# Auto-correlation, multi-head attention and routed expert layers with a shared expert

A Trainium2 kernel in raw Bass, and a series of changes to it. Each change is traced through the code, then its result is given.

`correlate`, `attention` and `experts` run one after another over 64 token tiles, taken in 16 groups of four, with many buffers holding two groups by parity. `groups` runs each engine's step as a software pipeline: the steps before `lo` and from `hi` on are unrolled with an integer `g`, and the rest run in a hardware loop where `g` is a register. Inside a block, engines are ordered only by semaphores; `wait` clamps an integer count to `most`, which is `NG` (16) unless a call gives another value, and passes a register count on unchanged. `nth` gives 16 counts for each DMA of one parity up to group `g`. In `attention` the vector engine forms `x2`, which the sync engine stores to `x2_dram`; `experts` reloads it into `x2g`, adds it to `x3`, and then adds the shared and the routed expert outputs.

## The inputs

The reference program's inputs, by name, type and shape:

~~~text
x: float32 [128, 64, 128]
ctx_1024: float32 [128, 64, 128]
L0_xattn_Wq: float32 [128, 8]
L0_xattn_bq: float32 [8]
L0_xattn_Wout: float32 [128, 128]
L0_xattn_bout: float32 [128]
L0_ffn_ln1_g: float32 [128]
L0_ffn_ln1_b: float32 [128]
L0_ffn_Wqkv: float32 [128, 384]
L0_ffn_bqkv: float32 [384]
L0_ffn_Wo: float32 [128, 128]
L0_ffn_bo: float32 [128]
L0_ffn_ln2_g: float32 [128]
L0_ffn_ln2_b: float32 [128]
L0_ffn_gate_w: float32 [128, 8]
L0_ffn_W1: float32 [8, 128, 512]
L0_ffn_b1: float32 [8, 512]
L0_ffn_W2: float32 [8, 512, 128]
L0_ffn_b2: float32 [8, 128]
L0_ffn_rW1: float32 [128, 512]
L0_ffn_rb1: float32 [512]
L0_ffn_rW2: float32 [512, 128]
L0_ffn_rb2: float32 [128]
L0_ffn_coef_w: float32 [128, 2]
L0_ffn_coef_b: float32 [2]
~~~

## The kernel

This version passes the check below. Parts that the changes do not touch are left out, as marked.

~~~python
from contextlib import ExitStack
import concourse.bass as bass
from concourse import mybir
F32 = mybir.dt.float32
BF16 = mybir.dt.bfloat16
I32 = mybir.dt.int32
ALU = mybir.AluOpType
ACT = mybir.ActivationFunctionType
AX = mybir.AxisListType
P = 128
B, L, D = 128, 64, 128
NT = B * L // P
GT = 4
NG = NT // GT
GB = GT * P // L
DQ = 8
H, DH = 16, 8
E = 8
FF = 512
FC = FF // P
SLOTS = NT + E
K_TOP = 11
EPS = 1e-5
NEG = -3.0e38
W1W = FF + FC
C_G1, C_B1, C_G2, C_B2, C_BQ, C_BK, C_BV, C_RB1 = 0, 1, 2, 3, 4, 5, 6, 7
C_MQ = C_RB1 + FC
C_MK = C_MQ + 4
NCOL = C_MK + 2
def groups(eng, step, first, last, lo, hi):
    for g in range(first, lo):
        step(g, g % 2)
    with eng.Fori(0, (hi - lo) // 2) as i:
        step(i * 2 + lo, 0)
        step(i * 2 + (lo + 1), 1)
    for g in range(hi, last + 1):
        step(g, g % 2)
def valid(g, n=NG):
    return not isinstance(g, int) or 0 <= g < n
def wait(eng, sem, count, most=NG):
    if isinstance(count, int):
        count = min(count, most)
        if count <= 0:
            return
    eng.wait_ge(sem, count)
def nth(g, par, most=NG):
    if isinstance(g, int):
        g = min(g, most - 2 + par)
    return 8 * (g - par + 2)
def settle(eng, cell):
    eng.memset(cell, 0.0)
def build(nc, a, out):
    ctx = ExitStack()
    with ctx:
        def sb(name, shape, dt=F32, scope=ctx):
            return scope.enter_context(nc.sbuf_tensor(name, shape, dt))
        def sem(name):
            return ctx.enter_context(nc.semaphore(name))
        bank = [ctx.enter_context(nc.psum_tensor(f"bank{i}", [P, 512], F32)) for i in range(6)]
        pair = ctx.enter_context(nc.psum_tensor("pair", [P, 2, 512], F32))
        corr_dram = nc.dram_tensor("corr_dram", [L, 2 * L], F32, kind="Internal").ap()
        shift_dram = nc.dram_tensor("shift_dram", [1, 2 * L], F32, kind="Internal").ap()
        xs_dram = nc.dram_tensor("xs_dram", [SLOTS * P, D], F32, kind="Internal").ap()
        ys_dram = nc.dram_tensor("ys_dram", [SLOTS * P, D], F32, kind="Internal").ap()
        xt_dram = nc.dram_tensor("xt_dram", [NG, P, GT * P], F32, kind="Internal").ap()
        cols = sb("cols", [P, NCOL])
        ident = sb("ident", [P, P])
        ones = sb("ones", [P, P])
        x3 = sb("x3", [P, NT, D])
        xh2 = sb("xh2", [P, NT, D])
        logits = sb("logits", [P, NT, E + 2])
        coefb = sb("coefb", [P, 2])
        s_const = sem("s_const")
        x2_dram = nc.dram_tensor("x2_dram", [B * L, D], F32, kind="Internal").ap()
        K = dict(x2_dram=x2_dram, nc=nc, a=a, out=out, sb=sb, sem=sem, bank=bank, pair=pair, cols=cols, ident=ident,
                 ones=ones, x3=x3, xh2=xh2, xt_dram=xt_dram, logits=logits, coefb=coefb, s_const=s_const,
                 corr_dram=corr_dram, shift_dram=shift_dram, xs_dram=xs_dram, ys_dram=ys_dram)
        with ExitStack() as mid:
            vts = sb("vts", [P, NT, 2, 4], scope=mid)
            m2 = sb("m2", [P, D], scope=mid)
            cvec = sb("cvec", [P, D], scope=mid)
            wo = sb("wo", [P, D], scope=mid)
            with ExitStack() as scope:
                correlate(K, scope, vts, m2, cvec, wo)
            with ExitStack() as scope:
                attention(K, scope, vts, m2, cvec, wo)
        with ExitStack() as scope:
            experts(K, scope)
def correlate(K, scope, vts, m2, cvec, wo):
    nc, a, bank, cols, ident, ones = K["nc"], K["a"], K["bank"], K["cols"], K["ident"], K["ones"]
    s_const, sem = K["s_const"], K["sem"]
    corr_dram, shift_dram = K["corr_dram"], K["shift_dram"]
    def sb(name, shape, dt=F32):
        return K["sb"](name, shape, dt, scope)
# ... lines 95 to 117 left out
    NCONST = 7
# ... lines 119 to 121 left out
    with nc.Block() as block:
        @block.sync
        def _(sp):
            sp.dma_start(ident[:], a["ident"]).then_inc(s_const, 16)
            sp.dma_start(wq8[:], a["wq8"]).then_inc(s_const, 16)
            def load(g, par):
                if valid(g):
                    wait(sp, t_c, g - 1)
                    sp.dma_start(cin[:, par], c_src[:, bass.ds(g * GT, GT), :]).then_inc(s_c[par], 16)
                    wait(sp, d_norm, g - 1)
                    sp.dma_start(xin[:, par], x_src[:, bass.ds(g * GT, GT), :]).then_inc(s_x[par], 16)
            groups(sp, load, 0, NG - 1, 2, NG)
        @block.gpsimd
        def _(pool):
            pool.dma_start(bq8[:], a["bq8"].partition_broadcast(P)).then_inc(s_constp, 16)
            pool.dma_start(cols[:], a["cols"]).then_inc(s_constp, 16)
            pool.dma_start(sel[:], a["sel"]).then_inc(s_constp, 16)
            pool.dma_start(wout[:], a["wout_rev"]).then_inc(s_constp, 16)
            pool.dma_start(bo_bc[:], a["bo"].partition_broadcast(P)).then_inc(s_constp, 16)
            pool.dma_start(wo[:], a["wo"]).then_inc(s_constp, 16)
            pool.dma_start(K["coefb"][:], a["coef_b"].partition_broadcast(P)).then_inc(s_constp, 16)
            pool.wait_ge(d_nh, 1)
            def rstd(g, par):
                if valid(g + 1):
                    o = 1 - par
                    wait(pool, d_st, g + 2)
                    wait(pool, d_norm, g)
                    pool.tensor_tensor(ve[:, o], mv[:, o, :, 1], eps[:], ALU.add).then_inc(p_ve, 1)
                    wait(pool, p_ve, g + 2)
                    pool.tensor_tensor(rs[:, o], ve[:, o], nhalf[:], ALU.pow).then_inc(p_rs, 1)
            groups(pool, rstd, -1, NG, 2, NG - 2)
        @block.vector
        def _(dve):
            nc.vector.memset(eps[:], EPS)
            nc.vector.memset(nhalf[:], -0.5).then_inc(d_nh, 1)
            nc.vector.memset(ones[:], 1.0)
            def step(g, par):
                o = 1 - par
                if valid(g + 1):
                    wait(dve, s_x[o], nth(g + 1, o), 16 * NG)
                    wait(dve, d_st, g)
                    for t in range(GT):
                        last = nc.vector.bn_stats(st6[:, o, t], xin[:, o, t])
                    last.then_inc(d_bs, 1)
                    wait(dve, d_bs, g + 2)
                    wait(dve, d_norm, g)
                    settle(nc.vector, idle[:])
                    for t in range(GT):
                        last = nc.vector.bn_aggr(mv[:, o, t], st6[:, o, t])
                    last.then_inc(d_st, 1)
                if valid(g):
                    wait(dve, p_rs, g + 1)
                    wait(dve, t_x, g - 1)
                    for t in range(GT):
                        last = nc.vector.tensor_scalar(xn[:, par, t], xin[:, par, t], mv[:, par, t, 0:1],
                                                       rs[:, par, t:t + 1], ALU.subtract, ALU.mult)
                    last.then_inc(d_norm, 1)
                if valid(g - 1):
                    if isinstance(g, int) and g == 1:
                        dve.wait_ge(s_constp, 16 * NCONST)
                    wait(dve, t_mm, g)
                    nc.vector.tensor_tensor(
                        kq[:, :, bass.ds((g - 1) * GT, GT), :],
                        bank[4 + o][:, 0:2 * GT * DQ].rearrange("p (w t j) -> p w t j", w=2, t=GT),
                        bq8[:].unsqueeze(1).unsqueeze(1).broadcast_to([P, 2, GT, DQ]),
                        ALU.add).then_inc(d_kq, 1)
            groups(dve, step, -1, NG, 2, NG - 2)
        @block.scalar
        def _(act):
            def step(g, par):
                if valid(g):
                    wait(act, t_mm, g - 1)
                    wait(act, t_c, g + 1)
                    nc.scalar.copy(cT[:, par], bank[par][:]).then_inc(e_c, 1)
                    wait(act, t_x, g + 1)
                    nc.scalar.copy(xT[:, par], bank[2 + par][:]).then_inc(e_x, 1)
            groups(act, step, 0, NG - 1, 2, NG)
        @block.tensor
        def _(pe):
            pe.wait_ge(s_const, 32)
            pe.wait_ge(s_constp, 16 * NCONST)
            def step(g, par):
                if valid(g):
                    wait(pe, s_c[par], nth(g, par), 16 * NG)
                    wait(pe, e_c, g - 1)
                    for t in range(GT):
                        last = nc.tensor.transpose(bank[par][:, t * P:(t + 1) * P], cin[:, par, t], ident[:])
                    last.then_inc(t_c, 1)
                    wait(pe, d_norm, g + 1)
                    wait(pe, e_x, g - 1)
                    for t in range(GT):
                        last = nc.tensor.transpose(bank[2 + par][:, t * P:(t + 1) * P], xn[:, par, t], ident[:])
                    last.then_inc(t_x, 1)
                if valid(g - 1):
                    o = 1 - par
                    wait(pe, e_x, g)
                    wait(pe, d_kq, g - 2)
                    for w, src in enumerate((cT, xT)):
                        for t in range(GT):
                            c = (w * GT + t) * DQ
                            last = nc.tensor.matmul(bank[4 + o][:, c:c + DQ], src[:, o, t * P:(t + 1) * P],
                                                    wq8[:], start=True, stop=True)
                    last.then_inc(t_mm, 1)
            groups(pe, step, 0, NG, 2, NG)
# ... lines 226 to 243 left out
    with nc.Block() as block:
        @block.sync
        def _(sp):
            sp.wait_ge(m_g2, 1)
            sp.dma_start(corr_dram, g2[:].rearrange("t a s -> t (a s)")).then_inc(m_gd, 16)
            sp.wait_ge(m_gd, 16)
            sp.dma_start(gs[:], bass.AP(corr_dram.tensor, 0, [[2 * L + 1, L], [1, L]])).then_inc(m_gl, 16)
            sp.wait_ge(m_w, 1)
            sp.dma_start(shift_dram, wrow[0:1].rearrange("p a s -> p (a s)")).then_inc(m_wd, 16)
            sp.wait_ge(m_wd, 16)
            sp.wait_ge(m_z, 1)
            for i in range(2):
                sp.dma_start(circ[i * L:(i + 1) * L, i * L:(i + 1) * L],
                             bass.AP(shift_dram.tensor, 0, [[1, L], [1, L]])).then_inc(m_wl, 16)
            sp.wait_ge(m_wl, 32)
        @block.tensor
        def _(pe):
            for w in range(2):
                for blk in range(4):
                    last = nc.tensor.transpose(bank[w][:, blk * P:(blk + 1) * P],
                                               kq[:, w, 16 * blk:16 * blk + 16, :].rearrange("p t j -> p (t j)"),
                                               ident[:])
                last.then_inc(m_t, 1)
            pe.wait_ge(m_e, 2)
            n = 0
            for blk in range(4):
                for b in range(2):
                    last = nc.tensor.matmul(bank[2][0:L, 0:L], kT[:, blk, b * L:(b + 1) * L],
                                            qT[:, blk, b * L:(b + 1) * L], start=(n == 0), stop=(n == 7))
                    n += 1
            last.then_inc(m_g, 1)
            for i in range(2):
                for blk in range(4):
                    for b in range(2):
                        c = (blk * 2 + b) * L
                        last = nc.tensor.matmul(bank[3][i * L:(i + 1) * L, c:c + L], kT[:, blk, b * L:(b + 1) * L],
                                                sel[:, i], start=True, stop=True)
            last.then_inc(m_v, 1)
            pe.wait_ge(m_bv, 1)
            nc.tensor.matmul(bank[5][:, 0:D], bvb[:], wo[:], start=True, stop=True).then_inc(m_cv, 1)
            pe.wait_ge(m_gl, 16)
            nc.tensor.matmul(bank[4][:, 0:L], ones[0:L, :], gs[:], start=True, stop=True).then_inc(m_cor, 1)
            pe.wait_ge(m_wl, 32)
            nc.tensor.matmul(bank[4][:, P:2 * P], circ[:], wout[:], start=True, stop=True).then_inc(m_m2, 1)
        @block.scalar
        def _(act):
            act.wait_ge(m_t, 2)
            nc.scalar.copy(qT[:].rearrange("p b l -> p (b l)"), bank[1][:]).then_inc(m_e, 1)
            act.wait_ge(m_link, 6)
            nc.scalar.activation(ew[:], cor[:], ACT.Exp, bias=nmax[:]).then_inc(m_ex, 1)
        @block.vector
        def _(dve):
            dve.wait_ge(m_t, 1)
            nc.vector.tensor_copy(kT[:].rearrange("p b l -> p (b l)"), bank[0][:]).then_inc(m_e, 1)
            nc.vector.memset(circ[:], 0.0).then_inc(m_z, 1)
            nc.vector.tensor_scalar(bvb[:], ones[:], cols[:, C_BV:C_BV + 1], None, ALU.mult).then_inc(m_bv, 1)
            dve.wait_ge(m_g, 1)
            nc.vector.tensor_copy(g2[:], bank[2][0:L, 0:L].unsqueeze(1).broadcast_to([L, 2, L])).then_inc(m_g2, 1)
# ... lines 302 to 330 left out
def attention(K, scope, vts, m2, cvec, wo):
    nc, a, bank, pair, cols, ident = K["nc"], K["a"], K["bank"], K["pair"], K["cols"], K["ident"]
    x3, xh2, xt_dram, logits, sem, s_const = K["x3"], K["xh2"], K["xt_dram"], K["logits"], K["sem"], K["s_const"]
    def sb(name, shape, dt=F32):
        return K["sb"](name, shape, dt, scope)
# ... lines 336 to 370 left out
    idle = sb("idle", [P, 1])
    bqm = sb("bqm", [P, 6])
    x2nT = sb("x2nT", [P, 2, GT * P])
    xh2s = sb("xh2s", [P, 2, GT, D])
    lgT = sb("lgT", [E + 2, GT * P])
    zero = sb("zero", [P, GT, D])
    g0, g1 = bank[0], bank[1]
    sbank = [bank[2], bank[3]]
    cd = bank[4]
    mps = bank[5][:, 0:P // 2].bitcast(BF16)
    lps = g1[:, 0:GT * (E + 2)]
    s_c2, s_z = sem("s_c2"), sem("s_z")
    s_xi, s_xt, s_x2 = ([sem(f"{n}{i}") for i in range(2)] for n in ("s_xi", "s_xt", "s_x2"))
    x2_dst = K["x2_dram"].rearrange("(t p) d -> p t d", p=P)
    (t_a, t_b, t_q, t_k, t_v, t_o, t_b2, t_g, t_l) = (sem("t_" + n) for n in "a b q k v o b2 g l".split())
    t_s, t_m, t_st, t_pv = (sem(n) for n in ("t_s", "t_m", "t_st", "t_pv"))
    e_vtx, e_qm, e_km, e_xh, e_x2n, e_lg, e_exp, e_mt = (
        sem("e_" + n) for n in "vtx qm km xh x2n lg exp mt".split())
    (d_c, d_max, d_mhi, d_mh, d_rd, d_ctx, d_xnT, d_qb, d_vm, d_x3, d_bsb, d_stb, d_xh2, d_x2, d_bs, d_st,
     d_x1, d_lg) = (sem("d_" + n) for n in
                    "c max mhi mh rd ctx xnT qb vm x3 bsb stb xh2 x2 bs st x1 lg".split())
    p_xb, p_c, p_b, p_rsb, p_r, p_x3, p_xh2 = (sem("p_" + n) for n in "xb c b rsb r x3 xh2".split())
    NC2 = 7
    LO, HI = 4, NG - 2
    FIRST, LAST = -2, NG + 2
    x_src = a["x"].rearrange("(t p) d -> p t d", p=P)
    with nc.Block() as block:
        @block.sync
        def _(sp):
            for dst, src in ((wqk[:], a["wqk"]), (wv[:], a["wv"]), (gc[:], a["gc"]), (identb[:], a["identb"]),
                             (msel[:], a["msel"]), (dmask[:], a["dmask"])):
                sp.dma_start(dst, src).then_inc(s_c2, 16)
            sp.dma_start(bout[:], a["bout"].partition_broadcast(P)).then_inc(s_c2, 16)
            def step(g, par):
                if valid(g + 3):
                    wait(sp, d_x2, g + 2)
                    sp.dma_start(xin[:, 1 - par], x_src[:, bass.ds((g + 3) * GT, GT), :]).then_inc(s_xi[1 - par], 16)
                if valid(g + 2):
                    wait(sp, d_x2, g + 3)
                    sp.dma_start(x2_dst[:, bass.ds((g + 2) * GT, GT), :], x2[:, par]).then_inc(s_x2[par], 16)
                if valid(g - 2):
                    wait(sp, e_x2n, g - 1)
                    sp.dma_start(xt_dram[bass.ds(g - 2, 1)].rearrange("g p c -> p (g c)"),
                                 x2nT[:, par]).then_inc(s_xt[par], 16)
            groups(sp, step, -3, LAST, LO, NG - 4)
            for i in range(2):
                sp.wait_ge(s_xt[i], 8 * NG)
                sp.wait_ge(s_x2[i], 8 * NG)
            sp.wait_ge(d_c, 1)
            zdst = K["xs_dram"].rearrange("(t p) d -> p t d", p=P)
            with sp.Fori(0, SLOTS // GT) as i:
                sp.dma_start(zdst[:, bass.ds(i * GT, GT), :], zero[:]).then_inc(s_z, 16)
            sp.wait_ge(s_z, 16 * (SLOTS // GT))
        @block.gpsimd
        def _(pool):
            pool.wait_ge(s_c2, 16 * NC2)
            pool.wait_ge(d_c, 1)
            bout_bc = bout[:].unsqueeze(1).broadcast_to([P, GT, D])
            cvec_bc = cvec[:].unsqueeze(1).broadcast_to([P, GT, D])
            def step(g, par):
                o = 1 - par
                if valid(g + 2):
                    wait(pool, s_xi[par], nth(g + 2, par), 16 * NG)
                    pool.tensor_tensor(xin[:, par], xin[:, par], bout_bc, ALU.add).then_inc(p_xb, 1)
                if valid(g - 1):
                    wait(pool, d_stb, g)
                    wait(pool, d_xh2, g - 1)
                    pool.tensor_tensor(veb[:], mvb[:, :, 1], eps[:], ALU.add).then_inc(p_b, 1)
                    wait(pool, p_b, g)
                    pool.tensor_tensor(rsb[:], veb[:], nhalf[:], ALU.pow).then_inc(p_rsb, 1)
                if valid(g + 2):
# ... lines 442 to 444 left out
                    n = (g + 2) * 5
                    pool.tensor_tensor(pw[:, 0], mv[:, par, :, 1], eps[:], ALU.add).then_inc(p_c, 1)
                    wait(pool, p_c, n + 1, 5 * NG)
                    pool.tensor_tensor(rs[:, par], pw[:, 0], nhalf[:], ALU.pow).then_inc(p_c, 1)
# ... lines 449 to 452 left out
                    wait(pool, p_c, n + 4, 5 * NG)
                    pool.tensor_tensor(pw[:, 3], pw[:, 2], eps[:], ALU.add).then_inc(p_c, 1)
                    wait(pool, p_c, n + 5, 5 * NG)
                    pool.tensor_tensor(r2[:, par], pw[:, 3], nhalf[:], ALU.pow).then_inc(p_r, 1)
                    wait(pool, d_x1, g + 3)
                    pool.tensor_tensor(x3[:, bass.ds((g + 2) * GT, GT), :], x1[:, par], cvec_bc,
                                       ALU.add).then_inc(p_x3, 1)
                if valid(g - 1):
                    wait(pool, d_xh2, g)
                    pool.tensor_copy(xh2[:, bass.ds((g - 1) * GT, GT), :], xh2s[:, o]).then_inc(p_xh2, 1)
            groups(pool, step, FIRST, LAST, LO, HI)
        @block.scalar
        def _(act):
# ... lines 466 to 472 left out
            def step(g, par):
                o = 1 - par
                for t in range(GT):
                    T = g * GT + t
                    if valid(T + 1, NT):
# ... lines 478 to 480 left out
                        nc.scalar.activation(pt[:, q].rearrange("p r b c -> p (r b c)"),
                                             pair[:].rearrange("p r c -> p (r c)"), ACT.Exp).then_inc(e_exp, 1)
                    if t == 0 and valid(g + 2):
                        wait(act, t_a, g + 1)
# ... lines 485 to 497 left out
                    if t == 3 and valid(g - 2):
                        wait(act, t_b2, g - 1)
                        wait(act, t_g, g - 3)
                        wait(act, s_xt[par], nth(g - 4, par), 16 * NG)
                        nc.scalar.activation(x2nT[:, par], g1[:], ACT.Identity,
                                             bias=cols[:, C_B2:C_B2 + 1],
                                             scale=cols[:, C_G2:C_G2 + 1]).then_inc(e_x2n, 1)
                    xpose_max(T, t)
                    if t == 0 and valid(g + 1):
# ... lines 507 to 528 left out
        def _(dve):
# ... lines 530 to 565 left out
            def step(g, par):
                o = 1 - par
                for t in range(GT):
                    T = g * GT + t
                    maxima(T, t)
                    if t == 0:
                        if valid(g + 1):
                            wait(dve, t_b, g + 2)
                            wait(dve, t_v, g)
                            nc.vector.tensor_scalar(xnT[:, o], g1[:], cols[:, C_G1:C_G1 + 1],
                                                    cols[:, C_B1:C_B1 + 1], ALU.mult, ALU.add).then_inc(d_xnT, 1)
                    if t == 1 and valid(g + 1):
                        wait(dve, e_qm, g + 2)
# ... lines 579 to 584 left out
                    if t == 2 and valid(g - 1):
# ... lines 586 to 588 left out
                        nc.vector.tensor_tensor(xg, xg, g1[:].rearrange("p (t d) -> p t d", t=GT),
                                                ALU.add).then_inc(d_x3, 1)
                        wait(dve, d_x3, g)
                        settle(nc.vector, idle[:])
# ... lines 593 to 601 left out
                    if t == 0 and valid(g - 3):
                        wait(dve, t_l, g - 2)
                        nc.vector.tensor_copy(logits[:, bass.ds((g - 3) * GT, GT), :],
                                              lps.rearrange("p (t e) -> p t e", t=GT)).then_inc(d_lg, 1)
                    if t == 1 and valid(g + 1):
                        wait(dve, t_v, g + 2)
                        wait(dve, t_pv, g * GT, NT)
                        for h2 in range(2):
                            rows = slice(h2 * L, (h2 + 1) * L)
                            dst = vm[rows, o].rearrange("p b r h (c e d) -> p (b r) (h c) (e d)", c=4, e=2)
                            last = nc.vector.tensor_copy(
                                dst[:, :, 0:16:5, h2 * DH:(h2 + 1) * DH],
                                g0[rows].rearrange("p (n h d) -> p n h d", h=4, d=DH))
                        last.then_inc(d_vm, 1)
                    if t == 2 and valid(g + 2):
                        wait(dve, t_a, g + 3)
                        wait(dve, p_xb, g + 3)
                        wait(dve, d_x1, g + 1)
                        wait(dve, s_x2[par], nth(g, par))
                        nc.vector.tensor_tensor(x2[:, par], g0[:].rearrange("p (t d) -> p t d", t=GT),
                                                xin[:, par], ALU.add).then_inc(d_x2, 1)
                        wait(dve, d_x2, g + 3)
                        for i in range(GT):
                            last = nc.vector.bn_stats(st6[:, i], x2[:, par, i])
                        last.then_inc(d_bs, 1)
                        wait(dve, d_bs, g + 3)
                        wait(dve, p_r, g + 1)
                        settle(nc.vector, idle[:])
                        for i in range(GT):
                            last = nc.vector.bn_aggr(mv[:, par, i], st6[:, i])
                        last.then_inc(d_st, 1)
                    if t == 3 and valid(g - 1):
# ... lines 634 to 636 left out
                        for i in range(GT):
                            last = nc.vector.tensor_scalar(xh2s[:, o, i], x3[:, (g - 1) * GT + i, :],
                                                           mvb[:, i, 0:1], rsb[:, i:i + 1], ALU.subtract, ALU.mult)
                        last.then_inc(d_xh2, 1)
# ... lines 641 to 650 left out
        def _(pe):
# ... lines 652 to 713 left out
            def step(g, par):
                o = 1 - par
                for t in range(GT):
                    T = g * GT + t
# ... lines 718 to 721 left out
                    if t == 0 and valid(g + 1):
                        wait(pe, e_xh, g + 2)
                        wait(pe, e_x2n, g - 2)
                        for i in range(GT):
                            last = nc.tensor.transpose(g1[:, i * P:(i + 1) * P], xh[:, o, i], ident[:])
                        last.then_inc(t_b, 1)
                    if t == 1 and valid(g + 1):
                        wait(pe, d_lg, g - 2)
                        nc.tensor.matmul(g1[:], wqk[:, D:2 * D], xnT[:, o], start=True, stop=True).then_inc(t_k, 1)
                    if t == 2 and valid(g - 1):
                        wait(pe, d_ctx, g * GT, NT)
                        wait(pe, e_km, g + 2)
                        wait(pe, d_lg, g - 2)
                        for i in range(GT):
                            last = nc.tensor.matmul(g1[:, i * P:(i + 1) * P], ctxT[:, o, i * P:(i + 1) * P], wo[:],
                                                    start=True, stop=True)
                        last.then_inc(t_o, 1)
                    if t == 3 and valid(g - 2):
                        wait(pe, d_xh2, g - 1)
                        wait(pe, d_x3, g)
                        wait(pe, d_lg, g - 2)
                        for i in range(GT):
                            last = nc.tensor.transpose(g1[:, i * P:(i + 1) * P], xh2s[:, par, i], ident[:])
                        last.then_inc(t_b2, 1)
                    weighted(g, T, t, par)
                    xpose_max(T, t)
                    if t == 0 and valid(g + 1):
                        wait(pe, d_xnT, g + 2)
                        wait(pe, e_lg, g - 2)
                        nc.tensor.matmul(g0[:], wqk[:, 0:D], xnT[:, o], start=True, stop=True).then_inc(t_q, 1)
                    if t == 0 and valid(g - 3):
                        wait(pe, e_lg, g - 2)
                        wait(pe, d_xnT, g + 2)
                        for i in range(GT):
                            last = nc.tensor.matmul(lps[:, i * (E + 2):(i + 1) * (E + 2)],
                                                    lgT[:, i * P:(i + 1) * P], ident[0:E + 2, 0:E + 2],
                                                    start=True, stop=True)
                        last.then_inc(t_l, 1)
# ... lines 760 to 774 left out
                    if t == 3 and valid(g - 2):
                        wait(pe, e_x2n, g - 1)
                        wait(pe, d_x2, g + 3)
                        wait(pe, d_vm, g + 2)
                        wait(pe, e_lg, g - 2)
# ... lines 780 to 782 left out
def experts(K, scope):
# ... lines 784 to 786 left out
    def sb(name, shape, dt=F32):
        return K["sb"](name, shape, dt, scope)
# ... lines 789 to 800 left out
    NW = 9
    with ExitStack() as rt:
        def rb(name, shape, dt=F32):
            return K["sb"](name, shape, dt, rt)
# ... lines 805 to 825 left out
        def per_tile(v):
            return v[:].unsqueeze(2).broadcast_to([P, NT, E])
        with nc.Block() as block:
            @block.sync
            def _(sp):
                for dst, src in ((prio[:], a["prio"].partition_broadcast(P)), (triu[:], a["triu"]),
                                 (oneb[:], a["oneb"]), (jrow[:], a["jrow"])):
                    sp.dma_start(dst, src).then_inc(s_r, 16)
                for dst, src in ((rw1[:], a["rw1"]), (rw2[:], a["rw2"]), (rb2[:], a["rb2"].partition_broadcast(P)),
                                 (b2[:], a["b2"]), (one[:], a["one"]), (w1[:, 0:4], a["w1"][:, 0:4]),
                                 (w2[:, 0:4], a["w2"][:, 0:4]), (w1[:, 4:8], a["w1"][:, 4:8]),
                                 (w2[:, 4:8], a["w2"][:, 4:8])):
                    sp.dma_start(dst, src).then_inc(s_w, 16)
            @block.scalar
            def _(act):
                act.wait_ge(r_e, 1)
                nc.scalar.activation(ex[:].rearrange("p t e -> p (t e)"), dif[:].rearrange("p t e -> p (t e)"),
                                     ACT.Exp).then_inc(r_ec, 1)
                act.wait_ge(r_e, 2)
                nc.scalar.activation(ec[:].rearrange("p t e -> p (t e)"), cl[:].rearrange("p t e -> p (t e)"),
                                     ACT.Exp).then_inc(r_ec, 1)
            @block.tensor
            def _(pe):
                pe.wait_ge(s_r, 64)
                pe.wait_ge(r_oh, 1)
                pe.wait_ge(r_cum, 1)
                nc.tensor.matmul(bank[0][:], triu[:], ohb[:].rearrange("p t e -> p (t e)"), start=True, stop=False)
                nc.tensor.matmul(bank[0][:], oneb[:], cumb[:, 0:NT].rearrange("p t e -> p (t e)"),
                                 start=False, stop=True)
                nc.tensor.matmul(bank[1][:, 0:E], oneb[:], cumb[:, NT], start=True, stop=True).then_inc(r_rank, 1)
            @block.vector
            def _(dve):
# ... lines 858 to 901 left out
                while k < E:
                    nc.vector.tensor_copy(small[:, i + 1, 0:k], small[:, i, 0:k])
                    link(nc.vector.tensor_tensor(small[:, i + 1, k:E], small[:, i, k:E], small[:, i, 0:E - k], ALU.add))
                    k, i = 2 * k, i + 1
                end = small[:, i]
                link(nc.vector.tensor_tensor(small[:, i + 1], end, small[:, 0], ALU.subtract))
                link(nc.vector.tensor_scalar(small[:, i + 2], small[:, i + 1], float(P), None, ALU.mult))
                link(nc.vector.tensor_tensor(cmp[:], jrow[:].unsqueeze(2).broadcast_to([1, SLOTS, E]),
                                             end[0:1].unsqueeze(1).broadcast_to([1, SLOTS, E]), ALU.is_ge))
                link(nc.vector.tensor_reduce(er[:], cmp[:], AX.X, ALU.add))
                link(nc.vector.tensor_scalar(eid[:], er[:], float(E - 1), None, ALU.min))
                link(nc.vector.tensor_tensor(tmp[:], bank[0][:].rearrange("p (t e) -> p t e", e=E),
                                             small[:, i + 2].unsqueeze(1).broadcast_to([P, NT, E]), ALU.add))
                link(nc.vector.tensor_tensor(tmp[:], tmp[:], oh[:], ALU.mult))
                link(nc.vector.tensor_reduce(r1[:], tmp[:], AX.X, ALU.add))
                nc.vector.tensor_copy(slot[:], r1[:]).then_inc(d_idx, 1)
                dve.wait_ge(d_idx, 1)
    hs = sb("hs", [P, 2, FC, GT * P])
    x2g = sb("x2g", [P, 2, GT, D])
    x2_v = K["x2_dram"].rearrange("(t p) d -> p t d", p=P)
    f_a = sem("f_a")
    tmp2 = sb("tmp2", [P, GT, D])
    xg = sb("xg", [P, 2, GT * P])
    xsl = sb("xsl", [P, 2, 2, D])
    xsT = sb("xsT", [P, 2, 2 * P])
    w1b = sb("w1b", [P, 2, W1W])
    hT = sb("hT", [P, 2, FC, P])
    ysb = sb("ysb", [P, 2, 2, D])
    gb = sb("gb", [P, 2, GT, D])
    rbank = bank[2]
    xbank = bank[3]
    s_sc = sem("s_sc")
    s_xr = [sem(f"s_xr{i}") for i in range(2)]
    s_xs, s_ys, s_g, s_out, s_xg = ([sem(f"{n}{i}") for i in range(2)] for n in "s_xs s_ys s_g s_out s_xg".split())
    f_l1, f_ge, f_l2, f_r, f_x3, f_fin = (sem("f_" + n) for n in "l1 ge l2 r x3 fin".split())
    x_tr, x_xt, x_w1, x_l1, x_ge, x_l2, x_y = (sem("x_" + n) for n in "tr xt w1 l1 ge l2 y".split())
    HALF = NG // 2
    NU = SLOTS // 2
    out_v = out.rearrange("(t p) d -> p t d", p=P)
    xs_v = xs_dram.rearrange("(t p) d -> p t d", p=P)
    ys_v = ys_dram.rearrange("(t p) d -> p t d", p=P)
    with nc.Block() as block:
        @block.sync
        def _(sp):
            sp.wait_ge(s_sc, 16 * NT)
            def step(u, par):
                if valid(u, NU):
                    wait(sp, x_tr, u - 1, NU)
                    sp.dma_start(xsl[:, par], xs_v[:, bass.ds(u * 2, 2), :]).then_inc(s_xs[par], 16)
                if valid(u - 2, NU):
                    wait(sp, x_y, 2 * (u - 1), SLOTS)
                    sp.dma_start(ys_v[:, bass.ds((u - 2) * 2, 2), :], ysb[:, par]).then_inc(s_ys[par], 16)
            groups(sp, step, 0, NU + 1, 2, NU)
            def store(g, par):
                wait(sp, f_fin, g + 1)
                sp.dma_start(out_v[:, bass.ds(g * GT, GT), :], gb[:, par]).then_inc(s_out[par], 16)
            groups(sp, store, 0, NG - 1, 2, NG)
            for i in range(2):
                sp.wait_ge(s_ys[i], 8 * NU)
                sp.wait_ge(s_out[i], 8 * NG)
        @block.gpsimd
        def _(pool):
            for T in range(NT):
                pool.indirect_dma_start(xs_dram, bass.IndirectOffsetOnAxis(ap=slot[:, T:T + 1], axis=0),
                                        xh2[:, T], None).then_inc(s_sc, 16)
            pool.wait_ge(s_sc, 16 * NT)
            for i in range(2):
                pool.wait_ge(s_ys[i], 8 * NU)
            for T in range(NT):
                g = T // GT
                if T % GT == 0:
                    wait(pool, s_out[g % 2], nth(g - 2, g % 2), 16 * NG)
                pool.indirect_dma_start(gb[:, g % 2, T % GT], None, ys_dram,
                                        bass.IndirectOffsetOnAxis(ap=slot[:, T:T + 1], axis=0)).then_inc(s_g[g % 2], 16)
        @block.scalar
        def _(act):
            def load(g, par):
                wait(act, f_l1, FC * (g - 1), FC * NG)
                act.dma_start(xg[:, par], xt_dram[bass.ds(g, 1)].rearrange("g p c -> p (g c)")).then_inc(s_xg[par], 16)
                wait(act, f_a, g - 1)
                act.dma_start(x2g[:, par], x2_v[:, bass.ds(g * GT, GT), :]).then_inc(s_xr[par], 16)
            def shared(lo, hi):
                load(lo, lo % 2)
                def step(g, par):
                    if not isinstance(g, int) or g + 1 < hi:
                        load(g + 1, 1 - par)
                    for j in range(FC):
                        wait(act, f_l2, g - 1)
                        wait(act, f_l1, FC * g + j + 1, FC * NG)
                        nc.scalar.activation(hs[:, par, j], bank[j % 2][:], ACT.Gelu,
                                             bias=cols[:, C_RB1 + j:C_RB1 + j + 1]).then_inc(f_ge, 1)
                groups(act, step, lo, hi - 1, lo + 2, hi - 2)
            shared(0, HALF)
            def step(u, par):
                for k in range(2):
                    v = u * 2 + k
                    wait(act, x_l1, v + 1, SLOTS)
                    wait(act, x_l2, v - 1, SLOTS)
                    for j in range(FC):
                        last = nc.scalar.activation(hT[:, k, j], pair[:, k, j * P:(j + 1) * P], ACT.Gelu,
                                                    bias=w1b[:, k, FF + j:FF + j + 1])
                    last.then_inc(x_ge, 1)
            groups(act, step, 0, NU - 1, 2, NU)
            shared(HALF, NG)
        @block.vector
        def _(dve):
            rb2_bc = rb2[:].unsqueeze(1).broadcast_to([P, GT, D])
            dve.wait_ge(s_w, 16 * NW)
            def shared(g, par):
                rows = x3[:, bass.ds(g * GT, GT), :]
                wait(dve, s_xr[par], nth(g, par))
                nc.vector.tensor_tensor(rows, rows, x2g[:, par], ALU.add).then_inc(f_a, 1)
                wait(dve, f_l2, g + 1)
                wait(dve, f_x3, g)
                nc.vector.tensor_tensor(tmp2[:], rbank[:].rearrange("p (t d) -> p t d", t=GT), rb2_bc,
                                        ALU.add).then_inc(f_r, 1)
                wait(dve, f_r, g + 1)
                wait(dve, f_a, g + 1)
                for i in range(GT):
                    T = g * GT + i
                    last = nc.vector.scalar_tensor_tensor(x3[:, T, :], tmp2[:, i], c1[:, bass.ds(T, 1)],
                                                          x3[:, T, :], ALU.mult, ALU.add)
                last.then_inc(f_x3, 1)
            def final(g, par):
                wait(dve, s_g[par], GT * nth(g, par), 16 * NT)
                wait(dve, f_x3, g + 1)
                for i in range(GT):
                    T = g * GT + i
                    last = nc.vector.scalar_tensor_tensor(gb[:, par, i], gb[:, par, i], c0g[:, bass.ds(T, 1)],
                                                          x3[:, T, :], ALU.mult, ALU.add)
                last.then_inc(f_fin, 1)
            groups(dve, shared, 0, HALF - 1, 0, HALF)
            def spread(u, par):
                wait(dve, x_tr, u + 1, NU)
                wait(dve, x_l1, 2 * (u - 1), SLOTS)
                nc.vector.tensor_scalar(xsT[:, par], xbank[:, 0:2 * P], cols[:, C_G2:C_G2 + 1],
                                        cols[:, C_B2:C_B2 + 1], ALU.mult, ALU.add).then_inc(x_xt, 1)
            def rows_out(v, pair_of_v, par, k):
                wait(dve, x_l2, v + 1, SLOTS)
                if k == 0:
                    wait(dve, s_ys[par], nth(pair_of_v - 2, par, NU), 16 * NU)
                nc.vector.tensor_copy(ysb[:, par, k], bank[4 + k][:, 0:D]).then_inc(x_y, 1)
            def step(u, par):
                if valid(u, NU):
                    spread(u, par)
                for k in range(2):
                    v = u * 2 + k
                    if valid(u, NU):
                        wait(dve, x_ge, v - 1, SLOTS)
                        e = dve.value_load(eid[0:1, bass.ds(v, 1)], min_val=0, max_val=E - 1)
                        nc.vector.tensor_copy(w1b[:, k], w1[:, e, :]).then_inc(x_w1, 1)
                    if valid(v - 1, SLOTS):
                        rows_out(v - 1, u - 1 + k, par if k else 1 - par, 1 - k)
            groups(dve, step, 0, NU, 2, NU)
            def tail(g, par):
                shared(g, par)
                final(g - HALF, par)
            groups(dve, tail, HALF, NG - 1, HALF, NG)
            groups(dve, final, HALF, NG - 1, HALF, NG)
        @block.tensor
        def _(pe):
            pe.wait_ge(s_w, 16 * NW)
            def shared(lo, hi):
                def step(g, par):
                    if not isinstance(g, int) or g < hi:
                        wait(pe, s_xg[par], nth(g, par), 16 * NG)
                        for j in range(FC):
                            wait(pe, f_ge, FC * g + j - 1, FC * NG)
                            nc.tensor.matmul(bank[j % 2][:], rw1[:, j * P:(j + 1) * P],
                                             xg[:, par],
                                             start=True, stop=True).then_inc(f_l1, 1)
                    if not isinstance(g, int) or g > lo:
                        wait(pe, f_ge, FC * g, FC * NG)
                        wait(pe, f_r, g - 1)
                        for i in range(GT):
                            for j in range(FC):
                                last = nc.tensor.matmul(rbank[:, i * P:(i + 1) * P],
                                                        hs[:, 1 - par, j, i * P:(i + 1) * P], rw2[:, j],
                                                        start=(j == 0), stop=(j == FC - 1))
                        last.then_inc(f_l2, 1)
                groups(pe, step, lo, hi, lo + 2, hi)
            shared(0, HALF)
            def turn(u, par):
                wait(pe, s_xs[par], nth(u, par, NU), 16 * NU)
                wait(pe, x_xt, u, NU)
                for k in range(2):
                    last = nc.tensor.transpose(xbank[:, k * P:(k + 1) * P], xsl[:, par, k], ident[:])
                last.then_inc(x_tr, 1)
            def layer2(v, k):
# ... lines 1091 to 1094 left out
                for j in range(FC):
                    nc.tensor.matmul(y, hT[:, k, j], w2[:, e, j * D:(j + 1) * D], start=(j == 0), stop=False)
                nc.tensor.matmul(y, one[0:1, :], b2[0:1, bass.ds(e * D, D)], start=False, stop=True).then_inc(x_l2, 1)
            def step(u, par):
                if isinstance(u, int) and u == 0:
# ... lines 1100 to 1117 left out
_OUT = ((B, L, D), "float32")
# ... lines 1119 to 1176 left out
def kernel(**inputs):
# ... lines 1178 to 1182 left out
    aps = {n: nc.dram_tensor(f"in_{n}", v.shape, mybir.dt.from_np(v.dtype), kind="ExternalInput").ap()
           for n, v in arrays.items()}
    out = nc.dram_tensor("out_0", (B * L, D), F32, kind="ExternalOutput").ap()
# ... lines 1186 to 1189 left out
~~~

## The check

Each version is built for the chip and then run in the instruction-level simulator with its race detector on. The run must end, and the outputs must be finite and agree with the reference within bounds. A version can fail by a data race (a PSUM bank conflict among them), a semaphore race, a deadlock, NaN or inf, wrong values, a read of memory that it has not written, or a refusal by the build. The simulator fills memory that was never written with NaN and refuses most reads of bytes that still belong to an earlier tile.

## Change 1, to the kernel above

~~~diff
--- before.py
+++ after.py
@@ -1030,7 +1030,7 @@
                     last = nc.vector.scalar_tensor_tensor(gb[:, par, i], gb[:, par, i], c0g[:, bass.ds(T, 1)],
                                                           x3[:, T, :], ALU.mult, ALU.add)
                 last.then_inc(f_fin, 1)
-            groups(dve, shared, 0, HALF - 1, 0, HALF)
+            groups(dve, shared, 0, HALF - 1, 2, HALF)
             def spread(u, par):
                 wait(dve, x_tr, u + 1, NU)
                 wait(dve, x_l1, 2 * (u - 1), SLOTS)
@@ -1056,7 +1056,7 @@
             def tail(g, par):
                 shared(g, par)
                 final(g - HALF, par)
-            groups(dve, tail, HALF, NG - 1, HALF, NG)
+            groups(dve, tail, HALF, NG - 1, HALF + 2, NG)
             groups(dve, final, HALF, NG - 1, HALF, NG)
         @block.tensor
         def _(pe):
~~~

The vector engine's `shared` and `tail` loops in `experts` now run their first two groups as unrolled Python steps, with the rest left in the hardware loop. Two things are to be checked: whether the unrolled `tail` steps wait on `s_xr[par]` for the count that their own `x2g` load brings, and whether `final` in those steps waits on `s_g[par]` for every gather into `gb[:, par]`.

`load` adds 16 to `s_xr[par]` per group, and `nth(g, par)` is `8 * (g - par + 2)`. With `HALF` equal to 8, the new call runs `tail` with the integers 8 and 9. The loads of groups 0, 2, 4, 6 and 8 bring `s_xr[0]` to 80, and `nth(8, 0)` is 80. The line `wait(dve, s_xr[par], nth(g, par))` gives no `most`, so `wait` clamps this integer to `NG`, 16.

Group 0 supplied that 16 long ago. The largest `s_xr[0]` count the vector engine has waited for is group 6's 64, a register count in the hardware loop. Group 8's add can therefore read `x2g[:, 0]` while the scalar queue's DMA is still writing it, and `wait(dve, f_l2, g + 1)` stands after the add.

In `final`, `g - HALF` is 0 and 1. `GT * nth(g, par)` is 64, below the cap of 1024, and equals four gathers of 16. That place holds; the read of `x2g` is a data race.

Verdict: it fails with a data race.

Result: the version failed with a data race.

~~~text
RaceCondition: Single-core race (core 0)
READ(x2g) without proper synchronization with prior op WRITE(x2g) that updates s_xr0 to 80, but this READ only waited on s_xr0 >= 64. The prior op is SDMA packets on HWDGE queue of Activation (qActDynamicHW) engines 0,1,2,3,4,5,6,7,8,9,10,11,12,13,14,15 (#17 on engine 0).
Prior Instruction I-5782 : ACT DMACopy wait:S[f_a]>=7 out=[dt.float32@x2g_set:[[1024, 128], [128, 4], [1, 128]]] in=[dt.float32@x2_dram_set+524288:[[128, 128], [16384, 4], [1, 128]]] queue=qActDynamicHW mode=Copy oob_is_err=True cce_op=AluOpType.bypass single_packet=False ant_dge_precooked=True  update:S[s_xr0]+=16
[cut]
~~~

## Change 2, to the kernel above

~~~diff
--- before.py
+++ after.py
@@ -71,8 +71,7 @@
         logits = sb("logits", [P, NT, E + 2])
         coefb = sb("coefb", [P, 2])
         s_const = sem("s_const")
-        x2_dram = nc.dram_tensor("x2_dram", [B * L, D], F32, kind="Internal").ap()
-        K = dict(x2_dram=x2_dram, nc=nc, a=a, out=out, sb=sb, sem=sem, bank=bank, pair=pair, cols=cols, ident=ident,
+        K = dict(nc=nc, a=a, out=out, sb=sb, sem=sem, bank=bank, pair=pair, cols=cols, ident=ident,
                  ones=ones, x3=x3, xh2=xh2, xt_dram=xt_dram, logits=logits, coefb=coefb, s_const=s_const,
                  corr_dram=corr_dram, shift_dram=shift_dram, xs_dram=xs_dram, ys_dram=ys_dram)
         with ExitStack() as mid:
@@ -380,8 +379,7 @@
     mps = bank[5][:, 0:P // 2].bitcast(BF16)
     lps = g1[:, 0:GT * (E + 2)]
     s_c2, s_z = sem("s_c2"), sem("s_z")
-    s_xi, s_xt, s_x2 = ([sem(f"{n}{i}") for i in range(2)] for n in ("s_xi", "s_xt", "s_x2"))
-    x2_dst = K["x2_dram"].rearrange("(t p) d -> p t d", p=P)
+    s_xi, s_xt = ([sem(f"{n}{i}") for i in range(2)] for n in ("s_xi", "s_xt"))
     (t_a, t_b, t_q, t_k, t_v, t_o, t_b2, t_g, t_l) = (sem("t_" + n) for n in "a b q k v o b2 g l".split())
     t_s, t_m, t_st, t_pv = (sem(n) for n in ("t_s", "t_m", "t_st", "t_pv"))
     e_vtx, e_qm, e_km, e_xh, e_x2n, e_lg, e_exp, e_mt = (
@@ -405,9 +403,6 @@
                 if valid(g + 3):
                     wait(sp, d_x2, g + 2)
                     sp.dma_start(xin[:, 1 - par], x_src[:, bass.ds((g + 3) * GT, GT), :]).then_inc(s_xi[1 - par], 16)
-                if valid(g + 2):
-                    wait(sp, d_x2, g + 3)
-                    sp.dma_start(x2_dst[:, bass.ds((g + 2) * GT, GT), :], x2[:, par]).then_inc(s_x2[par], 16)
                 if valid(g - 2):
                     wait(sp, e_x2n, g - 1)
                     sp.dma_start(xt_dram[bass.ds(g - 2, 1)].rearrange("g p c -> p (g c)"),
@@ -415,7 +410,6 @@
             groups(sp, step, -3, LAST, LO, NG - 4)
             for i in range(2):
                 sp.wait_ge(s_xt[i], 8 * NG)
-                sp.wait_ge(s_x2[i], 8 * NG)
             sp.wait_ge(d_c, 1)
             zdst = K["xs_dram"].rearrange("(t p) d -> p t d", p=P)
             with sp.Fori(0, SLOTS // GT) as i:
@@ -617,7 +611,6 @@
                         wait(dve, t_a, g + 3)
                         wait(dve, p_xb, g + 3)
                         wait(dve, d_x1, g + 1)
-                        wait(dve, s_x2[par], nth(g, par))
                         nc.vector.tensor_tensor(x2[:, par], g0[:].rearrange("p (t d) -> p t d", t=GT),
                                                 xin[:, par], ALU.add).then_inc(d_x2, 1)
                         wait(dve, d_x2, g + 3)
@@ -739,7 +732,6 @@
                     if t == 3 and valid(g - 2):
                         wait(pe, d_xh2, g - 1)
                         wait(pe, d_x3, g)
-                        wait(pe, d_lg, g - 2)
                         for i in range(GT):
                             last = nc.tensor.transpose(g1[:, i * P:(i + 1) * P], xh2s[:, par, i], ident[:])
                         last.then_inc(t_b2, 1)
@@ -917,9 +909,6 @@
                 nc.vector.tensor_copy(slot[:], r1[:]).then_inc(d_idx, 1)
                 dve.wait_ge(d_idx, 1)
     hs = sb("hs", [P, 2, FC, GT * P])
-    x2g = sb("x2g", [P, 2, GT, D])
-    x2_v = K["x2_dram"].rearrange("(t p) d -> p t d", p=P)
-    f_a = sem("f_a")
     tmp2 = sb("tmp2", [P, GT, D])
     xg = sb("xg", [P, 2, GT * P])
     xsl = sb("xsl", [P, 2, 2, D])
@@ -931,7 +920,6 @@
     rbank = bank[2]
     xbank = bank[3]
     s_sc = sem("s_sc")
-    s_xr = [sem(f"s_xr{i}") for i in range(2)]
     s_xs, s_ys, s_g, s_out, s_xg = ([sem(f"{n}{i}") for i in range(2)] for n in "s_xs s_ys s_g s_out s_xg".split())
     f_l1, f_ge, f_l2, f_r, f_x3, f_fin = (sem("f_" + n) for n in "l1 ge l2 r x3 fin".split())
     x_tr, x_xt, x_w1, x_l1, x_ge, x_l2, x_y = (sem("x_" + n) for n in "tr xt w1 l1 ge l2 y".split())
@@ -978,8 +966,6 @@
             def load(g, par):
                 wait(act, f_l1, FC * (g - 1), FC * NG)
                 act.dma_start(xg[:, par], xt_dram[bass.ds(g, 1)].rearrange("g p c -> p (g c)")).then_inc(s_xg[par], 16)
-                wait(act, f_a, g - 1)
-                act.dma_start(x2g[:, par], x2_v[:, bass.ds(g * GT, GT), :]).then_inc(s_xr[par], 16)
             def shared(lo, hi):
                 load(lo, lo % 2)
                 def step(g, par):
@@ -1007,16 +993,12 @@
         def _(dve):
             rb2_bc = rb2[:].unsqueeze(1).broadcast_to([P, GT, D])
             dve.wait_ge(s_w, 16 * NW)
-            def shared(g, par):
-                rows = x3[:, bass.ds(g * GT, GT), :]
-                wait(dve, s_xr[par], nth(g, par))
-                nc.vector.tensor_tensor(rows, rows, x2g[:, par], ALU.add).then_inc(f_a, 1)
+            def shared(g):
                 wait(dve, f_l2, g + 1)
                 wait(dve, f_x3, g)
                 nc.vector.tensor_tensor(tmp2[:], rbank[:].rearrange("p (t d) -> p t d", t=GT), rb2_bc,
                                         ALU.add).then_inc(f_r, 1)
                 wait(dve, f_r, g + 1)
-                wait(dve, f_a, g + 1)
                 for i in range(GT):
                     T = g * GT + i
                     last = nc.vector.scalar_tensor_tensor(x3[:, T, :], tmp2[:, i], c1[:, bass.ds(T, 1)],
@@ -1030,7 +1012,7 @@
                     last = nc.vector.scalar_tensor_tensor(gb[:, par, i], gb[:, par, i], c0g[:, bass.ds(T, 1)],
                                                           x3[:, T, :], ALU.mult, ALU.add)
                 last.then_inc(f_fin, 1)
-            groups(dve, shared, 0, HALF - 1, 0, HALF)
+            groups(dve, lambda g, par: shared(g), 0, HALF - 1, 0, HALF)
             def spread(u, par):
                 wait(dve, x_tr, u + 1, NU)
                 wait(dve, x_l1, 2 * (u - 1), SLOTS)
@@ -1054,7 +1036,7 @@
                         rows_out(v - 1, u - 1 + k, par if k else 1 - par, 1 - k)
             groups(dve, step, 0, NU, 2, NU)
             def tail(g, par):
-                shared(g, par)
+                shared(g)
                 final(g - HALF, par)
             groups(dve, tail, HALF, NG - 1, HALF, NG)
             groups(dve, final, HALF, NG - 1, HALF, NG)
~~~

The change removes the `x2_dram` round trip with its `x2g` add, and also the `d_lg` wait before the `t == 3` transposes into `g1`. Two things are to be checked: whether `x3` holds every residual term without `x2g`, and whether in every step, the last ones included, another wait orders the read of `lps` into `logits` before those transposes.

`x2` is `g0` plus `xin`, the input with `bout` added. The deleted `x2g` add put it into `x3`, and no other write to `x3` is changed, so every output row loses that addend.

`lps` lies in `g1`, bank 1. In step `g` the vector engine copies group `g - 3` out of `lps` at `t == 0`, and the tensor engine transposes group `g - 2` into `g1` at `t == 3`, after `d_xh2` reaches `g - 1` and `d_x3` reaches `g`. Up to step 16, count `g` of `d_x3` is fired at `t == 2` of the same vector step, behind the copy on a FIFO queue.

In step 17 `wait` clamps the `d_x3` count to 16. Step 16 already fired `d_x3` 16 at `t == 2` and `d_xh2` 16 at `t == 3`, both ahead of step 17's copy of group 14. The transposes of group 15 can thus write bank 1 while it is read, which the Trainium skill's PSUM page calls a collision. This race stops the run in `attention`, before the missing addend could show in the outputs.

Verdict: it fails with a data race.

Result: the version failed with a data race.

~~~text
PsumBankConflict: PSUM bank conflict (core 0): DVE READ(bank1) and the earlier PE WRITE(bank1) both use PSUM bank 1, partitions 0-31, and nothing orders them: the earlier instruction is PE instruction #4302 and engine DVE is only synchronized with PE instructions through #4298. Two engines may not access one 2048-byte PSUM bank within the same 32-partition quadrant at the same time, reads included and whether or not their bytes overlap (here partitions 0-127 on PE and 0-127 on DVE): the bank is one single-ported RAM per partition and the hardware does not arbitrate. On trn2 the NEFF runs to completion and NRT reports TRAINIUM_NC_ERROR_TYPE_PSUM_COLLISION (NRT_EXEC_COMPLETED_WITH_ERR, code 1004), a colliding read can return corrupted data and a colliding Activation or DVE write is mostly dropped; measured for every pairing of a PE write, an Activation read or write and a DVE read or write in one block, clean across quadrants and across banks. Order the two with a semaphore wait, or put them on different banks. (neuron-cc's scheduler fences such pairs, in a pass concourse does not run; Tile serializes the accesses to each PSUM bank.)
[cut]
~~~

## Change 3, to the kernel above

~~~diff
--- before.py
+++ after.py
@@ -71,8 +71,7 @@
         logits = sb("logits", [P, NT, E + 2])
         coefb = sb("coefb", [P, 2])
         s_const = sem("s_const")
-        x2_dram = nc.dram_tensor("x2_dram", [B * L, D], F32, kind="Internal").ap()
-        K = dict(x2_dram=x2_dram, nc=nc, a=a, out=out, sb=sb, sem=sem, bank=bank, pair=pair, cols=cols, ident=ident,
+        K = dict(nc=nc, a=a, out=out, sb=sb, sem=sem, bank=bank, pair=pair, cols=cols, ident=ident,
                  ones=ones, x3=x3, xh2=xh2, xt_dram=xt_dram, logits=logits, coefb=coefb, s_const=s_const,
                  corr_dram=corr_dram, shift_dram=shift_dram, xs_dram=xs_dram, ys_dram=ys_dram)
         with ExitStack() as mid:
@@ -380,8 +379,7 @@
     mps = bank[5][:, 0:P // 2].bitcast(BF16)
     lps = g1[:, 0:GT * (E + 2)]
     s_c2, s_z = sem("s_c2"), sem("s_z")
-    s_xi, s_xt, s_x2 = ([sem(f"{n}{i}") for i in range(2)] for n in ("s_xi", "s_xt", "s_x2"))
-    x2_dst = K["x2_dram"].rearrange("(t p) d -> p t d", p=P)
+    s_xi, s_xt = ([sem(f"{n}{i}") for i in range(2)] for n in ("s_xi", "s_xt"))
     (t_a, t_b, t_q, t_k, t_v, t_o, t_b2, t_g, t_l) = (sem("t_" + n) for n in "a b q k v o b2 g l".split())
     t_s, t_m, t_st, t_pv = (sem(n) for n in ("t_s", "t_m", "t_st", "t_pv"))
     e_vtx, e_qm, e_km, e_xh, e_x2n, e_lg, e_exp, e_mt = (
@@ -405,9 +403,6 @@
                 if valid(g + 3):
                     wait(sp, d_x2, g + 2)
                     sp.dma_start(xin[:, 1 - par], x_src[:, bass.ds((g + 3) * GT, GT), :]).then_inc(s_xi[1 - par], 16)
-                if valid(g + 2):
-                    wait(sp, d_x2, g + 3)
-                    sp.dma_start(x2_dst[:, bass.ds((g + 2) * GT, GT), :], x2[:, par]).then_inc(s_x2[par], 16)
                 if valid(g - 2):
                     wait(sp, e_x2n, g - 1)
                     sp.dma_start(xt_dram[bass.ds(g - 2, 1)].rearrange("g p c -> p (g c)"),
@@ -415,7 +410,6 @@
             groups(sp, step, -3, LAST, LO, NG - 4)
             for i in range(2):
                 sp.wait_ge(s_xt[i], 8 * NG)
-                sp.wait_ge(s_x2[i], 8 * NG)
             sp.wait_ge(d_c, 1)
             zdst = K["xs_dram"].rearrange("(t p) d -> p t d", p=P)
             with sp.Fori(0, SLOTS // GT) as i:
@@ -617,7 +611,6 @@
                         wait(dve, t_a, g + 3)
                         wait(dve, p_xb, g + 3)
                         wait(dve, d_x1, g + 1)
-                        wait(dve, s_x2[par], nth(g, par))
                         nc.vector.tensor_tensor(x2[:, par], g0[:].rearrange("p (t d) -> p t d", t=GT),
                                                 xin[:, par], ALU.add).then_inc(d_x2, 1)
                         wait(dve, d_x2, g + 3)
@@ -917,9 +910,6 @@
                 nc.vector.tensor_copy(slot[:], r1[:]).then_inc(d_idx, 1)
                 dve.wait_ge(d_idx, 1)
     hs = sb("hs", [P, 2, FC, GT * P])
-    x2g = sb("x2g", [P, 2, GT, D])
-    x2_v = K["x2_dram"].rearrange("(t p) d -> p t d", p=P)
-    f_a = sem("f_a")
     tmp2 = sb("tmp2", [P, GT, D])
     xg = sb("xg", [P, 2, GT * P])
     xsl = sb("xsl", [P, 2, 2, D])
@@ -931,7 +921,6 @@
     rbank = bank[2]
     xbank = bank[3]
     s_sc = sem("s_sc")
-    s_xr = [sem(f"s_xr{i}") for i in range(2)]
     s_xs, s_ys, s_g, s_out, s_xg = ([sem(f"{n}{i}") for i in range(2)] for n in "s_xs s_ys s_g s_out s_xg".split())
     f_l1, f_ge, f_l2, f_r, f_x3, f_fin = (sem("f_" + n) for n in "l1 ge l2 r x3 fin".split())
     x_tr, x_xt, x_w1, x_l1, x_ge, x_l2, x_y = (sem("x_" + n) for n in "tr xt w1 l1 ge l2 y".split())
@@ -978,8 +967,6 @@
             def load(g, par):
                 wait(act, f_l1, FC * (g - 1), FC * NG)
                 act.dma_start(xg[:, par], xt_dram[bass.ds(g, 1)].rearrange("g p c -> p (g c)")).then_inc(s_xg[par], 16)
-                wait(act, f_a, g - 1)
-                act.dma_start(x2g[:, par], x2_v[:, bass.ds(g * GT, GT), :]).then_inc(s_xr[par], 16)
             def shared(lo, hi):
                 load(lo, lo % 2)
                 def step(g, par):
@@ -1007,16 +994,12 @@
         def _(dve):
             rb2_bc = rb2[:].unsqueeze(1).broadcast_to([P, GT, D])
             dve.wait_ge(s_w, 16 * NW)
-            def shared(g, par):
-                rows = x3[:, bass.ds(g * GT, GT), :]
-                wait(dve, s_xr[par], nth(g, par))
-                nc.vector.tensor_tensor(rows, rows, x2g[:, par], ALU.add).then_inc(f_a, 1)
+            def shared(g):
                 wait(dve, f_l2, g + 1)
                 wait(dve, f_x3, g)
                 nc.vector.tensor_tensor(tmp2[:], rbank[:].rearrange("p (t d) -> p t d", t=GT), rb2_bc,
                                         ALU.add).then_inc(f_r, 1)
                 wait(dve, f_r, g + 1)
-                wait(dve, f_a, g + 1)
                 for i in range(GT):
                     T = g * GT + i
                     last = nc.vector.scalar_tensor_tensor(x3[:, T, :], tmp2[:, i], c1[:, bass.ds(T, 1)],
@@ -1030,7 +1013,7 @@
                     last = nc.vector.scalar_tensor_tensor(gb[:, par, i], gb[:, par, i], c0g[:, bass.ds(T, 1)],
                                                           x3[:, T, :], ALU.mult, ALU.add)
                 last.then_inc(f_fin, 1)
-            groups(dve, shared, 0, HALF - 1, 0, HALF)
+            groups(dve, lambda g, par: shared(g), 0, HALF - 1, 0, HALF)
             def spread(u, par):
                 wait(dve, x_tr, u + 1, NU)
                 wait(dve, x_l1, 2 * (u - 1), SLOTS)
@@ -1054,7 +1037,7 @@
                         rows_out(v - 1, u - 1 + k, par if k else 1 - par, 1 - k)
             groups(dve, step, 0, NU, 2, NU)
             def tail(g, par):
-                shared(g, par)
+                shared(g)
                 final(g - HALF, par)
             groups(dve, tail, HALF, NG - 1, HALF, NG)
             groups(dve, final, HALF, NG - 1, HALF, NG)
~~~

The change removes the `x2_dram` round trip: the store of `x2`, the reload into `x2g`, its add into `x3`, and their semaphores and waits. Two things are to be checked: whether `x3` as `attention` leaves it holds every residual term the output needs, and whether the remaining waits keep each `x2[:, par]` from being overwritten before all its readers finish.

In `attention`, gpsimd writes `x3` as `x1` plus `cvec_bc`, and the vector engine adds the projection in `g1`. In the version it starts from, `shared` then added `x2g`, the stored `x2`, before the expert terms. `x2` is `g0` plus `xin`, and `xin` is the raw input `x` plus `bout`: a full-size residual.

The diff deletes that addend and leaves every other write to `x3` as it was. `xh2s`, `x2nT` and the logits are made inside `attention`, ahead of the deleted add, so nothing downstream makes up for it. `final` writes `x3` plus the scaled gather, and each of the 8192 rows comes out short by its own `x2`.

In step `g`, group `g + 2` replaces group `g` in `x2[:, par]`. The deleted `s_x2` wait guarded the store, which is gone too. `bn_stats` of group `g` finished under `d_bs` count `g + 1` two steps earlier, and `wait(dve, d_x1, g + 1)` stays. The waits raise no fault; the values are wrong.

Verdict: it gives wrong values.

Result: the version gave wrong values.

~~~text
output 0 (128, 64, 128): relative error 1.889e-01 (under 2e-2 is asked for); farthest at (64, 62, 18): 18.43619155883789 for 23.532867431640625
~~~

## Change 4, to the kernel above

~~~diff
--- before.py
+++ after.py
@@ -617,7 +617,7 @@
                         wait(dve, t_a, g + 3)
                         wait(dve, p_xb, g + 3)
                         wait(dve, d_x1, g + 1)
-                        wait(dve, s_x2[par], nth(g, par))
+                        wait(dve, s_x2[par], nth(g, par), 16 * NG)
                         nc.vector.tensor_tensor(x2[:, par], g0[:].rearrange("p (t d) -> p t d", t=GT),
                                                 xin[:, par], ALU.add).then_inc(d_x2, 1)
                         wait(dve, d_x2, g + 3)
@@ -1009,7 +1009,7 @@
             dve.wait_ge(s_w, 16 * NW)
             def shared(g, par):
                 rows = x3[:, bass.ds(g * GT, GT), :]
-                wait(dve, s_xr[par], nth(g, par))
+                wait(dve, s_xr[par], nth(g, par), 16 * NG)
                 nc.vector.tensor_tensor(rows, rows, x2g[:, par], ALU.add).then_inc(f_a, 1)
                 wait(dve, f_l2, g + 1)
                 wait(dve, f_x3, g)
@@ -1030,7 +1030,7 @@
                     last = nc.vector.scalar_tensor_tensor(gb[:, par, i], gb[:, par, i], c0g[:, bass.ds(T, 1)],
                                                           x3[:, T, :], ALU.mult, ALU.add)
                 last.then_inc(f_fin, 1)
-            groups(dve, shared, 0, HALF - 1, 0, HALF)
+            groups(dve, shared, 0, HALF - 1, 2, HALF)
             def spread(u, par):
                 wait(dve, x_tr, u + 1, NU)
                 wait(dve, x_l1, 2 * (u - 1), SLOTS)
@@ -1056,7 +1056,7 @@
             def tail(g, par):
                 shared(g, par)
                 final(g - HALF, par)
-            groups(dve, tail, HALF, NG - 1, HALF, NG)
+            groups(dve, tail, HALF, NG - 1, HALF + 2, NG)
             groups(dve, final, HALF, NG - 1, HALF, NG)
         @block.tensor
         def _(pe):
~~~

The change gives the vector engine's `s_x2` and `s_xr` waits a cap of `16 * NG` and unrolls the first two groups of `shared` and `tail`. Two things are to be checked: whether each unrolled `s_xr[par]` wait names the count of its own `x2g` load, and whether every `s_x2[par]` count is reached by stores that do not depend on the waiting step.

`nth(g, par)` counts 16 per load of one parity. The unrolled `shared` groups 0 and 1 wait for 16, their first loads. The unrolled `tail` groups 8 and 9 give `nth` 80 each; the cap is now 256, so 80 is what they wait for. Loads 0, 2, 4, 6, 8 bring `s_xr[0]` to 80, and 1, 3, 5, 7, 9 bring `s_xr[1]` to 80. `load` for group 9 asks for `f_a` 8, which group 7's add has fired, so both counts are reachable.

The `s_x2[par]` wait runs where `valid(g + 2)` holds, steps -2 to 13. Steps -2 and -1 give 0 and return. Step 2 asks for 32, the stores of groups 0 and 2; step 13 asks for 112, below 256. The store of group `g` is issued in sync step `g - 2` after `d_x2` count `g + 1`, fired in vector step `g - 2`.

Earlier sync steps wait on `d_x2` and `e_x2n` counts of still earlier groups. Each count is thus fed by work at least two steps behind the waiting one.

Verdict: it passes the check.

Result: the version passed the check.
